# A change to a kernel

A Trainium2 kernel in raw Bass. Each change is traced through the code before it is run; then its result is given, and at the end why.

## The inputs

From the reference program:

~~~python
kernel_name = 'mk_macaron_d2_jaxref_r8_b773a1'
~~~

The reference program's inputs, by name, type and shape:

~~~text
L0_attn_x: float32 [8, 512, 256]
L0_attn_Wq: float32 [256, 256]
L0_attn_bq: float32 [256]
L0_attn_Wk: float32 [256, 256]
L0_attn_bk: float32 [256]
L0_attn_Wv: float32 [256, 256]
L0_attn_bv: float32 [256]
L0_attn_Wo: float32 [256, 256]
L0_attn_bo: float32 [256]
L0_ffn_gate_w: float32 [16, 256]
L0_ffn_sgate_w: float32 [1, 256]
L0_ffn_w13: float32 [16, 352, 256]
L0_ffn_w2: float32 [16, 256, 176]
L0_ffn_shared_gate_up_w: float32 [1408, 256]
L0_ffn_shared_down_w: float32 [256, 704]
L1_attn_S_n: float32 [2, 256]
L1_attn_W_Q: float32 [256, 256]
L1_attn_hh_b: float32 [256]
L1_attn_gn_weight: float32 [256]
L1_attn_gn_bias: float32 [256]
L1_ffn_W: float32 [256, 256]
L1_ffn_b: float32 [256]
L1_ffn_lora_A: float32 [8, 16, 256]
L1_ffn_lora_B: float32 [8, 256, 16]
L1_ffn_gate_w: float32 [8, 256]
L1_ffn_gate_b: float32 [8]
~~~

## The kernel

This version passes the check below. Parts that the changes do not touch are left out, as marked.

~~~python
from contextlib import ExitStack
import concourse.bass as bass
import numpy as np
from concourse import mybir
# ... lines 5 to 10 stand in the diff
P = 128
B, T, E = 8, 512, 256
TILES = T // P
KT = E // P
NE, TOPK = 16, 4
# ... lines 16 to 21 stand in the diff
ROWS = STACK + 3
LE, LK, R = 8, 2, 16
LR = LE * R
LCOLS = E + LR + LE
RD = 64
G, GC = 32, 8
# ... lines 28 to 30 left out
class Chain:
    def __init__(self, eng, sem, per, need):
        self.eng, self.sem, self.per, self.need = eng, sem, per, need
    def start(self, it):
        self.it, self.n = it, 0
    def step(self, ins, stand=None):
        self.n += 1
        ins.then_inc(self.sem, 1)
# ... lines 39 to 45 stand in the diff
        def sem(name):
            return ctx.enter_context(nc.semaphore(name))
        X = sb("X", [P, B * TILES, E])
        w13 = sb("w13", [P, KT, UNITS * 2 * I])
        w2 = sb("w2", [P, 2, UNITS * E])
# ... lines 51 to 60 left out
        bgate = sb("bgate", [P, LE])
        bmix = sb("bmix", [P, E])
        gnw = sb("gnw", [P, E])
        gnb = sb("gnb", [P, E])
        ident = sb("ident", [P, P])
# ... lines 66 to 72 stand in the diff
        mhalf = sb("mhalf", [P, G * TILES])
        stats = sb("stats", [P, TILES, 6])
        mv = sb("mv", [P, B * TILES, 2])
        mvb = sb("mvb", [P, TILES, 2])
        veps = sb("veps", [P, TILES])
# ... lines 78 to 89 stand in the diff
            if dt != F32:
                ap = ap.bitcast(dt)
            if len(shape) == 3:
                ap = ap.rearrange("p (a b) -> p a b", b=shape[2])
            if len(shape) == 4:
# ... lines 95 to 105 stand in the diff
        counted = []
        def sems(ph, names):
            made = {n: sem(f"{ph}_{n}") for n in names.split()}
# ... lines 109 to 118 stand in the diff
            eng.wait_ge(sem, n + 1)
        def stand(eng, sem, n):
            need(eng, sem, n)
            eng.sem_inc(s_stood, 1)
        def each_batch(eng):
            return eng.Fori(0, B)
        def ln_vector(v, s, b, with_stats=True):
            if with_stats:
                for j in range(TILES):
                    v.bn_stats(stats[:, j, :], X[:, b * TILES + j, :]).then_inc(s["stats"], 1)
                stand(v, s["stats"], (b + 1) * TILES)
                for j in range(TILES):
                    v.bn_aggr(mvb[:, j, :], stats[:, j, :]).then_inc(s["aggr"], 1)
                need(v, s["aggr"], (b + 1) * TILES)
                v.tensor_copy(mv[:, bass.ds(b * TILES, TILES), :], mvb[:, :, :]).then_inc(s["mv"], 1)
                need(v, s["rstd"], b + 1)
            need(v, s["xt"], b)
            for j in range(TILES):
                t = b * TILES + j
                v.tensor_scalar(xn[:, j, :], X[:, t, :], mv[:, t, 0:1], rstd[:, bass.ds(t, 1)],
                                ALU.subtract, ALU.mult).then_inc(s["xn"], 1)
        def ln_gpsimd(g, s, b):
# ... lines 141 to 143 left out
            g.tensor_tensor(rstd[:, bass.ds(b * TILES, TILES)], veps[:, :], mhalf[:, 0:TILES], ALU.pow).then_inc(s["rstd"], 1)
        def ln_tensor(t, s, b):
            need(t, s["xn"], (b + 1) * TILES)
            need(t, s["xnT"], b * KT)
            for k in range(KT):
                for j in range(TILES):
                    m = t.transpose(bank[k][:, j * P:(j + 1) * P], xn[:, j, k * P:(k + 1) * P], ident[:, :])
            m.then_inc(s["xt"], 1)
        def ln_scalar(a, s, b, natural=False):
            need(a, s["xt"], b + 1)
            need(a, s["prev"], b)
            for k in range(KT):
                if natural:
                    dst = xnT[:, k, :].rearrange("p (h t o) -> p h o t", h=2, o=2)
                    src = bank[k][:, :].rearrange("p (h o t) -> p h o t", h=2, o=2)
                else:
                    dst, src = xnT[:, k, :], bank[k][:, :]
                a.activation(dst, src, ACT.Copy).then_inc(s["xnT"], 1)
        used[0] = 0
        lg = part([P, TILES, NE + 1])
        lgs = part([P, TILES, NE])
        top8 = part([P, TILES, 8])
# ... lines 166 to 177 stand in the diff
                ln_tensor(t, s, b)
                need(t, s["xnT"], (b + 1) * KT)
                need(t, s["lg"], b)
                for j in range(TILES):
                    for k in range(KT):
# ... lines 183 to 199 stand in the diff
                need(v, s["prev"], b + 1)
                v.tensor_copy(lg[:, :, :], psL).then_inc(s["lg"], 1)
                stand(v, s["lg"], b + 1)
                for j in range(TILES):
                    ins = v.max(top8[:, j, :], lg[:, j, 0:NE])
                ch.step(ins, stand)
                for j in range(TILES):
# ... lines 207 to 307 stand in the diff
        qk = part([P, 2 * H, D])
        rc = part([P, 2 * H, D])
        rs = part([P, 2 * H, D])
        V = part([P, TILES, H, D + 1])
# ... lines 312 to 319 left out
        on, oT = xn, xnT
# ... lines 321 to 532 left out
        used[0] = 0
# ... lines 534 to 543 left out
        gT = part([LR, T])
        def lora_tensor(t, s):
            with each_batch(t) as b:
                ln_tensor(t, s, b)
                need(t, s["xnT"], (b + 1) * KT)
                need(t, s["x"], b * TILES)
                for j in range(TILES):
                    for k in range(KT):
                        m = t.matmul(bank[2 + j][:, 0:LCOLS], xnT[:, k, j * P:(j + 1) * P], wl[:, k, :],
                                     start=(k == 0), stop=(k == KT - 1))
                    m.then_inc(s["up"], 1)
                need(t, s["gated"], b + 1)
                for j in range(TILES):
                    m = t.transpose(bank[6][:, j * P:(j + 1) * P], gxa[:, j, :], ident[:, :])
                m.then_inc(s["tr"], 1)
                need(t, s["gT"], b + 1)
                for j in range(TILES):
                    m = t.matmul(bank[2 + j][:, 0:E], gT[:, j * P:(j + 1) * P], wlb[:, :], start=False, stop=True,
                                 skip_group_check=True)
                    m.then_inc(s["lora"], 1)
        def lora_scalar(a, s):
            with each_batch(a) as b:
                need(a, s["xt"], b + 1)
                need(a, s["up"], b * TILES)
                for k in range(KT):
                    a.activation(xnT[:, k, :], bank[k][:, :], ACT.Copy).then_inc(s["xnT"], 1)
                need(a, s["lg"], b + 1)
                a.activation(lex[:, :, :], ldiff[:, :, :], ACT.Exp).then_inc(s["ex"], 1)
                need(a, s["tr"], b + 1)
                a.activation(gT[:, :], bank[6][:, :], ACT.Copy).then_inc(s["gT"], 1)
        def lora_gpsimd(g, s):
            with each_batch(g) as b:
                ln_gpsimd(g, s, b)
        def lora_vector(v, s):
            ch = Chain(v, s["chain"], 11, need)
            with each_batch(v) as b:
# ... lines 580 to 582 left out
                for j in range(TILES):
                    ins = v.tensor_tensor(llg[:, j, :], bank[2 + j][:, E + LR:LCOLS], bgate[:, :], ALU.add)
                ch.step(ins, stand)
                for j in range(TILES):
                    ins = v.max(ltop[:, j, :], llg[:, j, :])
                ch.step(ins)
                v.tensor_tensor(ldiff[:, :, :], ltop[:, :, 1:2], ltop[:, :, 0:1], ALU.subtract).then_inc(s["lg"], 1)
                for j in range(TILES):
                    ins = v.max_index(lidx[:, j, :], ltop[:, j, :], llg[:, j, :])
                ch.step(ins)
# ... lines 593 to 599 stand in the diff
                ch.step(v.tensor_tensor(lgw[:, :, 1:2], lex[:, :, :], lgw[:, :, 0:1], ALU.mult))
                ch.step(v.tensor_tensor(loh[:, :, :, :], loh[:, :, :, :],
                                        lgw[:, :, :].unsqueeze(3).to_broadcast([P, TILES, LK, LE]), ALU.mult))
                ch.step(v.tensor_reduce(lgm[:, :, :], loh[:, :, :, :].rearrange("p j k e -> p j e k"), AX_X, ALU.add))
                for j in range(TILES):
                    ins = v.tensor_tensor(gxa[:, j, :].rearrange("p (e r) -> p e r", r=R),
                                          bank[2 + j][:, E:E + LR].rearrange("p (e r) -> p e r", r=R),
                                          lgm[:, j, :].unsqueeze(2).to_broadcast([P, LE, R]), ALU.mult)
                ins.then_inc(s["gated"], 1)
                for j in range(TILES):
                    ins = v.tensor_tensor(X[:, b * TILES + j, :], X[:, b * TILES + j, :], blh[:, :], ALU.add)
                ch.step(ins)
                for j in range(TILES):
                    t = b * TILES + j
                    need(v, s["lora"], t + 1)
                    v.scalar_tensor_tensor(out=X[:, t, :], in0=bank[2 + j][:, 0:E], scalar=0.5, in1=X[:, t, :],
                                           op0=ALU.mult, op1=ALU.add).then_inc(s["x"], 1)
                ch.end()
        used[0] = 0
# ... lines 619 to 656 left out
        def mix_vector(v):
            s = mi
            ch = Chain(v, s["chain"], 14, need)
            with each_batch(v) as b:
# ... lines 661 to 682 left out
                wide = [P, TILES * G, GC]
# ... lines 684 to 694 left out
                for c in range(KT):
                    for hf in range(2):
                        x = X[:, b * TILES + 2 * c + hf, :]
                        src = bank[6 + c][:, hf * E:(hf + 1) * E].rearrange("p (o t) -> p t o", o=2)
                        ins = v.tensor_tensor(x.rearrange("p (t o) -> p t o", o=2), x.rearrange("p (t o) -> p t o", o=2), src,
                                              ALU.add)
                    ins.then_inc(s["x"], 1)
                need(v, s["x"], (b + 1) * KT)
                ch.end()
# ... lines 704 to 712 stand in the diff
            for b in range(B):
                sp.dma_start(X[:, bass.ds(b * TILES, TILES), :].rearrange("p (h o) e -> p h (o e)", o=2), x[b]).then_inc(s_w["x"], 16)
# ... lines 715 to 727 stand in the diff
                sp.dma_start(o[b], X[:, bass.ds(b * TILES, TILES), :].rearrange("p (h o) e -> p h (o e)", o=2)).then_inc(s_out, 16)
# ... lines 729 to 734 stand in the diff
                g.dma_start(dst, d[name]).then_inc(s_w["const"], 16)
            g.dma_start(rope_a[:, :, :, :], d["rope_a"].rearrange("p (n s c) -> p n s c", n=TILES, s=2)).then_inc(s_w["const"], 16)
            g.dma_start(rope_m[:, :, :, :], d["rope_m"].rearrange("p (n s c) -> p n s c", n=TILES, s=2)).then_inc(s_w["const"], 16)
            for dst, name in BIASES:
                n = d[name].shape[0]
                g.dma_start(dst, d[name].rearrange("(a n) -> a n", a=1).to_broadcast([P, n])).then_inc(s_w["const"], 16)
            for dst, name in WEIGHTS:
                g.dma_start(dst[:, :, :], d[name].rearrange("(k p) n -> p k n", p=P)).then_inc(s_w["const"], 16)
# ... lines 743 to 803 stand in the diff
            v.wait_ge(s_w["x"], 16 * B)
            def close(ph, sem_x, n):
                need(v, sem_x, n)
# ... lines 807 to 816 stand in the diff
                elif ph == "mx":
# ... lines 818 to 832 stand in the diff
        cos = np.repeat(np.cos(ang), 2, -1)
        sin = np.stack([-np.sin(ang), np.sin(ang)], -1).reshape(cos.shape)
        return np.stack([cos, sin], -2).astype(np.float32)
    p, n = np.arange(P)[:, None], np.arange(TILES)[None, :]
# ... lines 837 to 839 left out
def kernel(**inputs):
# ... lines 841 to 861 left out
    host.update(tables())
    nc = _bacc.Bacc("TRN2", target_bir_lowering=False, num_devices=1)
    arrays, d = {}, {}
    for name, v in host.items():
# ... lines 866 to 871 stand in the diff
~~~

## The check

Each version is built for the chip and then run in the instruction-level simulator with its race detector on. The run must end, and the outputs must be finite and agree with the reference within bounds. A version can fail by a data race, a semaphore race, a deadlock, NaN or inf, wrong values, a read of memory that it has not written, or a refusal by the build. The simulator fills memory that was never written with NaN and refuses most reads of bytes that still belong to an earlier tile. The race detector takes semaphore waits and drains, with what follows from them, as order. Queue order serves between TensorE's matmuls and transposes, except in the row-tile case below; on another engine it does not order a compute instruction's write after an earlier compute instruction's read, whatever the distance. It also counts as data races, when nothing orders them, two engines on one PSUM bank and 32-partition quadrant, reads included; two matmuls from different row tiles of one tiling mode into one bank and quadrant; and two Pool instructions in which different Q7 cores both read or both write the same 16 partitions, the cores being counted from each operand's start partition. A wait on an engine's compute instruction covers its earlier compute instructions. Most reads of SBUF or PSUM bytes last written under another tensor's name are refused, padding included.

## Change 1, to the kernel above

~~~diff
--- before.py
+++ after.py
@@ -5,6 +5,7 @@
 F32 = mybir.dt.float32
 BF16 = mybir.dt.bfloat16
 U32 = mybir.dt.uint32
+I32 = mybir.dt.int32
 ALU = mybir.AluOpType
 ACT = mybir.ActivationFunctionType
 AX_X = mybir.AxisListType.X
@@ -16,6 +17,7 @@
 I = 176
 SH = 704 // I
 UNITS = NE + SH
+SLOT_TILES = B * T * TOPK // P + NE
 HK = I // 2
 H, D = 16, 16
 STACK = 6 * D
@@ -39,7 +41,7 @@
         (stand or self.need)(self.eng, self.sem, self.it * self.per + self.n)
     def end(self):
         assert self.n == self.per, self.n
-def build(nc, d, out):
+def build(nc, d, XS, YS, out):
     with ExitStack() as ctx:
         def sb(name, shape, dt=F32):
             return ctx.enter_context(nc.sbuf_tensor(name, shape, dt))[(slice(None),) * len(shape)]
@@ -66,7 +68,10 @@
         identb = sb("identb", [P, P], BF16)
         mask_qk = sb("mask_qk", [P, P], BF16)
         mask_kq = sb("mask_kq", [P, P], BF16)
-        iota16 = sb("iota16", [P, NE])
+        iota = sb("iota", [P, SLOT_TILES])
+        tri = sb("tri", [P, P], BF16)
+        ones = sb("ones", [P, P], BF16)
+        zeros = sb("zeros", [P, E])
         rope_a = sb("rope_a", [P, TILES, 2, D])
         rope_m = sb("rope_m", [P, TILES, 2, RD])
         epsc = sb("epsc", [P, G * TILES])
@@ -78,12 +83,11 @@
         rstd = sb("rstd", [P, B * TILES])
         xn = sb("xn", [P, TILES, E])
         xnT = sb("xnT", [P, KT, T])
-        ffn_coef = sb("ffn_coef", [P, B * TILES, UNITS])
         work = sb("work", [P, WORK])
         used = [0]
         def part(shape, dt=F32):
             n = int(np.prod(shape[1:]))
-            words = n if dt in (F32, U32) else (n + 1) // 2
+            words = n if dt in (F32, U32, I32) else (n + 1) // 2
             ap = work[0:shape[0], used[0]:used[0] + words]
             used[0] += words
             assert used[0] <= WORK, used[0]
@@ -95,11 +99,13 @@
                 ap = ap.rearrange("p (a b c) -> p a b c", b=shape[2], c=shape[3])
             return ap
         bank = [ctx.enter_context(nc.psum_tensor(f"bank{i}", [P, 512], F32))[:, :] for i in range(8)]
-        s_w = {n: sem(f"s_{n}") for n in ("x", "const", "ffn")}
+        s_w = {n: sem(f"s_{n}") for n in ("x", "const", "ffn", "slots")}
         s_init = sem("s_init")
         s_out = sem("s_out")
         s_pool = sem("s_pool")
         s_go = sem("s_go")
+        s_zero = sem("s_zero")
+        s_again = sem("s_again")
         s_stood = sem("s_stood")
         PHASES = ("f0", "at", "f1", "l0", "mx", "l1")
         done = {p: sem(f"done_{p}") for p in PHASES}
@@ -109,10 +115,12 @@
             counted.extend(made.values())
             return made
         PREP = "stats aggr mv veps rstd xn xt xnT prev"
-        ro = {p: sems(p + "r", PREP + " logits lg chain ex") for p in ("f0", "f1")}
-        un = {p: sems(p + "u", "xn xt xnT up act hid tr hT down acc") for p in ("f0", "f1")}
+        mo = sems("mo", PREP + " logits lg chain ex member count ichain ready sxn sfree gidx comb cchain "
+                  "u_xn u_xt u_xnT u_up u_act u_hid u_tr u_hT u_down u_acc "
+                  "ld0 ld1 ld2 ld3 r_tx r_xT r_up r_act r_hid r_tr r_hT r_down r_ys st0 st1 st2 st3")
+        dmas = [{n: sem(f"f{layer}_{n}") for n in ("scat", "gat0", "gat1")} for layer in range(2)]
         at = sems("at", PREP + " qk v qkb vb rot_c chain split tr qkT s mx m3 m3T m3s maxrow st pexp pv osb on onT oT wo tmp x")
-        lo = {p: sems(p, PREP + " up lg chain ex gated tr gT lora x") for p in ("l0", "l1")}
+        lo = sems("lo", PREP + " up lg chain ex gated tr gT lora x")
         mi = sems("mx", PREP + " up chain th ve rs tr x")
         block = ctx.enter_context(nc.Block())
         def need(eng, sem, n):
@@ -166,12 +174,38 @@
         idx8 = part([P, TILES, 8], U32)
         idxf = part([P, TILES, 8])
         ex = part([P, TILES, NE + 1])
+        exk = part([P, TILES, TOPK])
         den = part([P, TILES])
         rden = part([P, TILES])
         onehot = part([P, TILES, TOPK, NE])
+        chosen = part([P, B * TILES * TOPK, NE], BF16)
+        chosen4 = chosen.rearrange("p (t k) e -> p t k e", k=TOPK)
+        member = part([P, B * TILES, NE], BF16)
+        wk = part([P, B * TILES, TOPK])
+        wsh = part([P, B * TILES])
+        slot = part([P, B * TILES * TOPK], U32)
+        slots16 = part([P, 2, TILES * TOPK], U32)
+        tile_e = part([P, SLOT_TILES], I32)
+        ntile = part([P, 2, NE])
+        ntile_i = part([P, NE], I32)
         sg = part([P, 2, I])
         hid = part([P, 2, I])
         hT = part([HK, 2, 2 * P])
+        xT = part([P, 2, 2 * P])
+        region_a = used[0]
+        big = part([P, SLOT_TILES * NE])
+        region_a_end = used[0]
+        used[0] = region_a
+        xs = part([P, 4, E])
+        ys = part([P, 4, E])
+        used[0] = region_a_end
+        region_b = used[0]
+        tot = part([P, 2, B * TILES, NE])
+        pos = part([P, B * TILES, NE])
+        used[0] = region_b
+        xsc = part([P, 2, TILES, E])
+        used[0] = region_b
+        got = part([P, 2, TOPK, E])
         psL = bank[2][:, 0:TILES * 32].rearrange("p (j c) -> p j c", c=32)[:, :, 0:NE + 1]
         def router_tensor(t, s):
             with each_batch(t) as b:
@@ -183,17 +217,22 @@
                         m = t.matmul(bank[2][:, j * 32:j * 32 + NE + 1], xnT[:, k, j * P:(j + 1) * P],
                                      gates_w[:, k, :], start=(k == 0), stop=(k == KT - 1))
                 m.then_inc(s["prev"], 1)
+            need(t, s["member"], 1)
+            members = member.rearrange("p t e -> p (t e)")
+            t.matmul(bank[3][:, :], tri[:, :], members, start=True, stop=True)
+            t.matmul(bank[4][:, :], ones[:, :], members, start=True, stop=True).then_inc(s["count"], 1)
         def router_scalar(a, s):
             with each_batch(a) as b:
                 ln_scalar(a, s, b)
                 need(a, s["logits"], b + 1)
-                a.activation(ex[:, :, 0:NE], lgs[:, :, :], ACT.Exp).then_inc(s["ex"], 1)
+                a.activation(ex[:, :, 0:NE], lgs[:, :, :], ACT.Exp)
+                a.activation(exk[:, :, :], idxf[:, :, 0:TOPK], ACT.Exp)
                 a.activation(ex[:, :, NE:NE + 1], lg[:, :, NE:NE + 1], ACT.Exp, scale=-1.0).then_inc(s["ex"], 1)
         def router_gpsimd(g, s):
             with each_batch(g) as b:
                 ln_gpsimd(g, s, b)
         def router_vector(v, s):
-            ch = Chain(v, s["chain"], 12, need)
+            ch = Chain(v, s["chain"], 10, need)
             with each_batch(v) as b:
                 ch.start(b)
                 ln_vector(v, s, b)
@@ -207,101 +246,317 @@
                     ins = v.max_index(idx8[:, j, :], top8[:, j, :], lg[:, j, 0:NE])
                 ch.step(ins)
                 ch.step(v.tensor_copy(idxf[:, :, :], idx8[:, :, :]))
+                ch.step(v.tensor_tensor(
+                    chosen4[:, bass.ds(b * TILES, TILES), :, :],
+                    idxf[:, :, 0:TOPK].unsqueeze(3).to_broadcast([P, TILES, TOPK, NE]),
+                    iota[:, 0:NE].unsqueeze(1).unsqueeze(1).to_broadcast([P, TILES, TOPK, NE]), ALU.is_equal))
+                v.tensor_reduce(member[:, bass.ds(b * TILES, TILES), :],
+                                chosen4[:, bass.ds(b * TILES, TILES), :, :].rearrange("p j k e -> p j e k"), AX_X, ALU.max)
                 v.tensor_tensor(lgs[:, :, :], lg[:, :, 0:NE], top8[:, :, 0:1].to_broadcast([P, TILES, NE]),
+                                ALU.subtract)
+                v.tensor_tensor(idxf[:, :, 0:TOPK], top8[:, :, 0:TOPK], top8[:, :, 0:1].to_broadcast([P, TILES, TOPK]),
                                 ALU.subtract).then_inc(s["logits"], 1)
-                ch.step(v.tensor_tensor(
-                    onehot[:, :, :, :], idxf[:, :, 0:TOPK].unsqueeze(3).to_broadcast([P, TILES, TOPK, NE]),
-                    iota16[:, :].unsqueeze(1).unsqueeze(1).to_broadcast([P, TILES, TOPK, NE]), ALU.is_equal))
-                need(v, s["ex"], 2 * b + 2)
+                need(v, s["ex"], b + 1)
                 ch.step(v.tensor_reduce(den[:, :], ex[:, :, 0:NE], AX_X, ALU.add))
                 ch.step(v.reciprocal(rden[:, :], den[:, :]))
                 ch.step(v.tensor_scalar(rden[:, :], rden[:, :], 0.5, None, ALU.mult))
-                ch.step(v.tensor_tensor(lgs[:, :, :], ex[:, :, 0:NE],
-                                        rden[:, :].unsqueeze(2).to_broadcast([P, TILES, NE]), ALU.mult))
-                ch.step(v.tensor_tensor(onehot[:, :, :, :], onehot[:, :, :, :],
-                                        lgs[:, :, :].unsqueeze(2).to_broadcast([P, TILES, TOPK, NE]), ALU.mult))
-                v.tensor_reduce(ffn_coef[:, bass.ds(b * TILES, TILES), 0:NE],
-                                onehot[:, :, :, :].rearrange("p j k e -> p j e k"), AX_X, ALU.add)
+                v.tensor_tensor(wk[:, bass.ds(b * TILES, TILES), :], exk[:, :, :],
+                                rden[:, :].unsqueeze(2).to_broadcast([P, TILES, TOPK]), ALU.mult)
                 ch.step(v.tensor_scalar(den[:, :], ex[:, :, NE], 2.0, 2.0, ALU.mult, ALU.add))
                 ch.step(v.reciprocal(rden[:, :], den[:, :]))
-                ch.step(v.tensor_copy(ffn_coef[:, bass.ds(b * TILES, TILES), NE:UNITS],
-                                      rden[:, :].unsqueeze(2).to_broadcast([P, TILES, SH])))
+                ch.step(v.tensor_copy(wsh[:, bass.ds(b * TILES, TILES)], rden[:, :]))
                 ch.end()
+            v.tensor_copy(den[:, :], rden[:, :]).then_inc(s["member"], 1)
+            c = Chain(v, s["ichain"], 24, need)
+            c.start(0)
+            need(v, s["count"], 1)
+            c.step(v.tensor_copy(tot[:, 0].rearrange("p t e -> p (t e)"), bank[4][:, :]))
+            src, n = 0, 1
+            while n < B * TILES:
+                v.tensor_copy(tot[:, 1 - src, 0:n, :], tot[:, src, 0:n, :])
+                c.step(v.tensor_tensor(tot[:, 1 - src, n:, :], tot[:, src, n:, :], tot[:, src, 0:B * TILES - n, :], ALU.add))
+                src, n = 1 - src, 2 * n
+            flat = tot[:, 1 - src].rearrange("p t e -> p (t e)")
+            c.step(v.tensor_tensor(flat, tot[:, src].rearrange("p t e -> p (t e)"), bank[4][:, :], ALU.subtract))
+            c.step(v.tensor_tensor(pos.rearrange("p t e -> p (t e)"), flat, bank[3][:, :], ALU.add))
+            c.step(v.tensor_scalar(ntile_i[:, :], tot[:, src, B * TILES - 1, :], 1.0 / P,
+                                   (P - 1.0) / P - 0.5 + 0.5 / P, ALU.mult, ALU.add))
+            c.step(v.tensor_copy(ntile[:, 0, :], ntile_i[:, :]))
+            e_src, n = 0, 1
+            while n < NE:
+                v.tensor_copy(ntile[:, 1 - e_src, 0:n], ntile[:, e_src, 0:n])
+                c.step(v.tensor_tensor(ntile[:, 1 - e_src, n:], ntile[:, e_src, n:], ntile[:, e_src, 0:NE - n], ALU.add))
+                e_src, n = 1 - e_src, 2 * n
+            ends = ntile[:, e_src, :]
+            starts = ntile[:, 1 - e_src, :]
+            c.step(v.tensor_copy(starts, ntile_i[:, :]))
+            c.step(v.tensor_tensor(starts, ends, starts, ALU.subtract))
+            c.step(v.tensor_scalar(starts, starts, float(P), None, ALU.mult))
+            c.step(v.tensor_tensor(pos[:, :, :], pos[:, :, :], starts.unsqueeze(1).to_broadcast([P, B * TILES, NE]), ALU.add))
+            picked = big[:, 0:B * TILES * TOPK * NE].rearrange("p (t k e) -> p t k e", k=TOPK, e=NE)
+            c.step(v.tensor_tensor(picked, chosen4[:, :, :, :], pos[:, :, :].unsqueeze(2).to_broadcast([P, B * TILES, TOPK, NE]),
+                                   ALU.mult))
+            slotf = tot[:, 0].rearrange("p t e -> p (t e)")[:, 0:B * TILES * TOPK]
+            c.step(v.tensor_reduce(slotf, big[:, 0:B * TILES * TOPK * NE].rearrange("p (a e) -> p a e", e=NE), AX_X, ALU.add))
+            c.step(v.tensor_copy(slot[:, :], slotf))
+            table = big[0:1, :].rearrange("p (i e) -> p i e", e=NE)
+            wide = [1, SLOT_TILES, NE]
+            c.step(v.tensor_tensor(table, iota[0:1, :].unsqueeze(2).to_broadcast(wide), ends[0:1].unsqueeze(1).to_broadcast(wide),
+                                   ALU.is_ge))
+            tef = pos.rearrange("p t e -> p (t e)")[0:1, 0:SLOT_TILES]
+            c.step(v.tensor_reduce(tef, table, AX_X, ALU.add))
+            c.step(v.tensor_scalar(tile_e[0:1, :], tef, float(NE - 1), None, ALU.min))
+            c.end()
+            v.tensor_copy(den[:, :], rden[:, :]).then_inc(s["ready"], 1)
         AHEAD = 2
-        def unit_up(t, s, u, j, e):
-            need(t, s["hid"], u + 1)
+        NU = SH * TILES
+        HALF = B // 2
+        def shared_tensor(t, s, b):
+            need(t, s["u_xn"], (b + 1) * TILES)
+            need(t, s["u_xnT"], b * KT)
             for k in range(KT):
-                m = t.matmul(bank[2 + j % 2][:, 0:2 * I], xnT[:, k, j * P:(j + 1) * P],
-                             w13[:, k, bass.ds(e * (2 * I), 2 * I)], start=(k == 0), stop=(k == KT - 1))
-            m.then_inc(s["up"], 1)
-        def unit_tr(t, s, u, j):
-            need(t, s["hid"], u + 1 + AHEAD)
-            need(t, s["hT"], u + 1)
-            for c in range(2):
-                m = t.transpose(bank[4 + j % 2][0:HK, c * P:(c + 1) * P], hid[:, j % 2, c * HK:(c + 1) * HK],
-                                ident[:, :])
-            m.then_inc(s["tr"], 1)
-        def unit_down(t, s, u, j, e):
-            need(t, s["hT"], u + 1 + AHEAD)
-            need(t, s["acc"], u + 1)
-            for c in range(2):
-                m = t.matmul(bank[6 + j % 2][:, 0:E], hT[:, j % 2, c * P:(c + 1) * P],
-                             w2[0:HK, c, bass.ds(e * E, E)], start=(c == 0), stop=(c == 1))
-            m.then_inc(s["down"], 1)
-        def units_tensor(t, s):
-            with each_batch(t) as b:
-                ln_tensor(t, s, b)
-                stand(t, s["xnT"], (b + 1) * KT)
-                with t.Fori(0, UNITS) as e:
-                    u = (b * UNITS + e) * TILES
-                    for j in range(TILES + 2):
-                        if j < TILES:
-                            unit_up(t, s, u + j, j, e)
-                        if 1 <= j <= TILES:
-                            unit_tr(t, s, u + j - 1, j - 1)
-                        if j >= 2:
-                            unit_down(t, s, u + j - 2, j - 2, e)
-        def units_scalar(a, s):
-            a.sem_inc(s["hT"], AHEAD)
-            with each_batch(a) as b:
-                need(a, s["xt"], b + 1)
-                need(a, s["up"], b * UNITS * TILES)
+                for j in range(TILES):
+                    m = t.transpose(bank[k][:, j * P:(j + 1) * P], xn[:, j, k * P:(k + 1) * P], ident[:, :])
+            m.then_inc(s["u_xt"], 1)
+            need(t, s["u_xnT"], (b + 1) * KT)
+            for q in range(NU + 2):
+                if q < NU:
+                    e, j = NE + q // TILES, q % TILES
+                    need(t, s["u_hid"], b * NU + q + 1)
+                    for k in range(KT):
+                        m = t.matmul(bank[2 + q % 2][:, 0:2 * I], xnT[:, k, j * P:(j + 1) * P],
+                                     w13[:, k, e * 2 * I:(e + 1) * 2 * I], start=(k == 0), stop=(k == KT - 1))
+                    m.then_inc(s["u_up"], 1)
+                if 1 <= q <= NU:
+                    i = q - 1
+                    need(t, s["u_hid"], b * NU + i + 1 + AHEAD)
+                    need(t, s["u_hT"], b * NU + i + 1)
+                    for c in range(2):
+                        m = t.transpose(bank[4 + i % 2][0:HK, c * P:(c + 1) * P], hid[:, i % 2, c * HK:(c + 1) * HK], ident[:, :])
+                    m.then_inc(s["u_tr"], 1)
+                if q >= 2:
+                    i = q - 2
+                    e = NE + i // TILES
+                    need(t, s["u_hT"], b * NU + i + 1 + AHEAD)
+                    need(t, s["u_acc"], b * NU + i + 1)
+                    for c in range(2):
+                        m = t.matmul(bank[6 + i % 2][:, 0:E], hT[:, i % 2, c * P:(c + 1) * P], w2[0:HK, c, e * E:(e + 1) * E],
+                                     start=(c == 0), stop=(c == 1))
+                    m.then_inc(s["u_down"], 1)
+        def shared_scalar(a, s, b):
+            need(a, s["u_xt"], b + 1)
+            need(a, s["u_up"], b * NU)
+            for k in range(KT):
+                a.activation(xnT[:, k, :], bank[k][:, :], ACT.Copy).then_inc(s["u_xnT"], 1)
+            for q in range(NU + 1):
+                if q < NU:
+                    need(a, s["u_up"], b * NU + q + 1)
+                    need(a, s["u_hid"], b * NU + q + 1)
+                    a.activation(sg[:, q % 2, :], bank[2 + q % 2][:, 0:I], ACT.Silu).then_inc(s["u_act"], 1)
+                if q >= 1:
+                    i = q - 1
+                    need(a, s["u_tr"], b * NU + i + 1 + AHEAD)
+                    need(a, s["u_down"], b * NU + i + 1)
+                    a.activation(hT[:, i % 2, :], bank[4 + i % 2][0:HK, 0:2 * P], ACT.Copy).then_inc(s["u_hT"], 1)
+        def shared_vector(v, s, b, between):
+            need(v, s["u_xt"], b)
+            for j in range(TILES):
+                t = b * TILES + j
+                v.tensor_scalar(xn[:, j, :], X[:, t, :], mv[:, t, 0:1], rstd[:, bass.ds(t, 1)],
+                                ALU.subtract, ALU.mult).then_inc(s["u_xn"], 1)
+            for q in range(NU + 2):
+                if q < NU:
+                    need(v, s["u_act"], b * NU + q + 1)
+                    need(v, s["u_tr"], b * NU + q + 1)
+                    v.scalar_tensor_tensor(out=hid[:, q % 2, :], in0=sg[:, q % 2, :], scalar=wsh[:, bass.ds(b * TILES + q % TILES, 1)],
+                                           in1=bank[2 + q % 2][:, I:2 * I], op0=ALU.mult, op1=ALU.mult).then_inc(s["u_hid"], 1)
+                if q >= 2:
+                    i = q - 2
+                    t = b * TILES + i % TILES
+                    need(v, s["u_down"], b * NU + i + 1 + AHEAD)
+                    v.tensor_tensor(X[:, t, :], X[:, t, :], bank[6 + i % 2][:, 0:E], ALU.add).then_inc(s["u_acc"], 1)
+                    between(i)
+        def scatter_vector(v, s, b, h):
+            need(v, s["sfree"], b + 1)
+            v.tensor_copy(slots16[:, h, :], slot[:, bass.ds(b * TILES * TOPK, TILES * TOPK)])
+            for j in range(TILES):
+                t = b * TILES + j
+                ins = v.tensor_scalar(xsc[:, h, j, :], X[:, t, :], mv[:, t, 0:1], rstd[:, bass.ds(t, 1)], ALU.subtract, ALU.mult)
+            ins.then_inc(s["sxn"], 1)
+        def scatter_gpsimd(g, s, dma, b, h):
+            need(g, s["sxn"], b + 1)
+            g.sem_inc(s_stood, 1)
+            for j in range(TILES):
+                for k in range(TOPK):
+                    c = j * TOPK + k
+                    g.indirect_dma_start(XS[:, :], bass.IndirectOffsetOnAxis(slots16[:, h, c:c + 1], 0),
+                                         xsc[:, h, j, :], None).then_inc(dma["scat"], 16)
+            g.wait_ge(dma["scat"], (b + 1) * TILES * TOPK * 16)
+            g.sem_inc(s["sfree"], 1)
+        def gather_gpsimd(g, s, dma, tile, q):
+            need(g, s["comb"], tile + 1)
+            g.sem_inc(s_stood, 1)
+            for k in range(TOPK):
+                c = (q % (2 * TILES)) * TOPK + k
+                idx = slots16.rearrange("p a c -> p (a c)")[:, c:c + 1]
+                g.indirect_dma_start(got[:, q % 2, k, :], None, YS[:, :], bass.IndirectOffsetOnAxis(idx, 0)).then_inc(dma[f"gat{q % 2}"], 16)
+        def combine_vector(v, s, dma, ch, i, q):
+            tile = i * 2 * TILES + q
+            need(v, s["u_acc"], (i + HALF) * NU + 2 * q + 2 + AHEAD)
+            v.wait_ge(dma[f"gat{q % 2}"], (i * TILES + q // 2 + 1) * TOPK * 16)
+            for k in range(TOPK):
+                ins = v.scalar_tensor_tensor(out=X[:, tile, :], in0=got[:, q % 2, k, :], scalar=wk[:, tile, k:k + 1],
+                                             in1=X[:, tile, :], op0=ALU.mult, op1=ALU.add)
+                if k < TOPK - 1:
+                    ch.step(ins)
+            ins.then_inc(s["comb"], 1)
+            need(v, s["comb"], tile + 1 + AHEAD)
+        UNROLL = 4
+        def routed(eng, step):
+            for r in range(UNROLL):
+                step(0, r, lambda lag, r=r: 0 <= r - lag)
+            with eng.Fori(1, SLOT_TILES // UNROLL - 1) as n:
+                for r in range(UNROLL):
+                    step(n, r, lambda lag: True)
+            for r in range(UNROLL + 2):
+                n = SLOT_TILES // UNROLL - 1
+                step(n, r, lambda lag, r=r: r - lag < UNROLL)
+        def expert_of(t, i):
+            return t.value_load(tile_e[0:1, bass.ds(i, 1)], min_val=0, max_val=NE - 1)
+        def routed_tensor(t, s):
+            def turn(n, r):
+                i = n * UNROLL + r
+                need(t, s[f"ld{r % UNROLL}"], 16 * (n + r // UNROLL + 1))
+                need(t, s["r_xT"], i + 1)
                 for k in range(KT):
-                    a.activation(xnT[:, k, :], bank[k][:, :], ACT.Copy).then_inc(s["xnT"], 1)
-                with a.Fori(0, UNITS) as e:
-                    u = (b * UNITS + e) * TILES
-                    for j in range(TILES + 1):
-                        if j < TILES:
-                            need(a, s["up"], u + j + 1)
-                            need(a, s["hid"], u + j + 1)
-                            a.activation(sg[:, j % 2, :], bank[2 + j % 2][:, 0:I], ACT.Silu).then_inc(s["act"], 1)
-                        if j >= 1:
-                            i = j - 1
-                            need(a, s["tr"], u + i + 1 + AHEAD)
-                            need(a, s["down"], u + i + 1)
-                            a.activation(hT[:, i % 2, :], bank[4 + i % 2][0:HK, 0:2 * P], ACT.Copy).then_inc(s["hT"], 1)
-        def units_vector(v, s):
-            v.sem_inc(s["hid"], AHEAD)
-            v.sem_inc(s["acc"], AHEAD)
-            v.sem_inc(s["tr"], AHEAD)
-            v.sem_inc(s["down"], AHEAD)
-            with each_batch(v) as b:
-                ln_vector(v, s, b, with_stats=False)
-                with v.Fori(0, UNITS) as e:
-                    u = (b * UNITS + e) * TILES
-                    for j in range(TILES + 2):
-                        if j < TILES:
-                            need(v, s["act"], u + j + 1)
-                            need(v, s["tr"], u + j + 1)
-                            v.scalar_tensor_tensor(out=hid[:, j % 2, :], in0=sg[:, j % 2, :],
-                                                   scalar=ffn_coef[:, b * TILES + j, bass.ds(e, 1)],
-                                                   in1=bank[2 + j % 2][:, I:2 * I],
-                                                   op0=ALU.mult, op1=ALU.mult).then_inc(s["hid"], 1)
-                        if j >= 2:
-                            i = j - 2
-                            t = b * TILES + i
-                            need(v, s["down"], u + i + 1 + AHEAD)
-                            v.tensor_tensor(X[:, t, :], X[:, t, :], bank[6 + i % 2][:, 0:E], ALU.add).then_inc(s["acc"], 1)
+                    m = t.transpose(bank[r % 2][:, k * P:(k + 1) * P], xs[:, r % UNROLL, k * P:(k + 1) * P], ident[:, :])
+                m.then_inc(s["r_tx"], 1)
+            def step(n, r, has):
+                i = n * UNROLL + r
+                if has(-1):
+                    turn(n, r + 1)
+                if has(0):
+                    e = expert_of(t, i)
+                    need(t, s["r_xT"], i + 1 + AHEAD)
+                    need(t, s["r_hid"], i + 1)
+                    for k in range(KT):
+                        m = t.matmul(bank[2 + r % 2][:, 0:2 * I], xT[:, r % 2, k * P:(k + 1) * P],
+                                     w13[:, k, bass.ds(e * (2 * I), 2 * I)], start=(k == 0), stop=(k == KT - 1))
+                    m.then_inc(s["r_up"], 1)
+                if has(1):
+                    h = (r - 1) % 2
+                    need(t, s["r_hid"], i + AHEAD)
+                    need(t, s["r_hT"], i)
+                    for c in range(2):
+                        m = t.transpose(bank[4 + h][0:HK, c * P:(c + 1) * P], hid[:, h, c * HK:(c + 1) * HK], ident[:, :])
+                    m.then_inc(s["r_tr"], 1)
+                if has(2):
+                    h = r % 2
+                    e = expert_of(t, i - 2)
+                    need(t, s["r_hT"], i - 1 + AHEAD)
+                    need(t, s["r_ys"], i - 1)
+                    for c in range(2):
+                        m = t.matmul(bank[6 + h][:, 0:E], hT[:, h, c * P:(c + 1) * P], w2[0:HK, c, bass.ds(e * E, E)],
+                                     start=(c == 0), stop=(c == 1))
+                    m.then_inc(s["r_down"], 1)
+            need(t, s["u_acc"], HALF * NU + AHEAD)
+            turn(0, 0)
+            routed(t, step)
+        def routed_scalar(a, s):
+            def copy_x(n, r):
+                i = n * UNROLL + r
+                need(a, s["r_tx"], i + 1 + UNROLL)
+                need(a, s["r_up"], i + 1)
+                a.activation(xT[:, r % 2, :], bank[r % 2][:, 0:2 * P], ACT.Copy).then_inc(s["r_xT"], 1)
+            def step(n, r, has):
+                i = n * UNROLL + r
+                if has(-1):
+                    copy_x(n, r + 1)
+                if has(0):
+                    need(a, s["r_up"], i + 1 + AHEAD)
+                    need(a, s["r_hid"], i + 1)
+                    a.activation(sg[:, r % 2, :], bank[2 + r % 2][:, 0:I], ACT.Silu).then_inc(s["r_act"], 1)
+                if has(1):
+                    h = (r - 1) % 2
+                    need(a, s["r_tr"], i + AHEAD)
+                    need(a, s["r_down"], i)
+                    a.activation(hT[:, h, :], bank[4 + h][0:HK, 0:2 * P], ACT.Copy).then_inc(s["r_hT"], 1)
+            copy_x(0, 0)
+            routed(a, step)
+        def routed_vector(v, s):
+            def step(n, r, has):
+                i = n * UNROLL + r
+                if has(0):
+                    need(v, s["r_act"], i + 1)
+                    need(v, s["r_tr"], i + 1)
+                    v.tensor_tensor(hid[:, r % 2, :], sg[:, r % 2, :], bank[2 + r % 2][:, I:2 * I], ALU.mult).then_inc(s["r_hid"], 1)
+                if has(2):
+                    need(v, s["r_down"], i - 1 + AHEAD)
+                    need(v, s[f"st{(r - 2) % UNROLL}"], 16 * (n + (r - 2) // UNROLL))
+                    v.tensor_copy(ys[:, (r - 2) % UNROLL, :], bank[6 + r % 2][:, 0:E]).then_inc(s["r_ys"], 1)
+            routed(v, step)
+        def routed_sync(sp, s, dma):
+            def load(n, r):
+                i = n * UNROLL + r
+                need(sp, s["r_tx"], i + 1)
+                sp.dma_start(xs[:, r % UNROLL, :], XS[bass.ds(i * P, P), :]).then_inc(s[f"ld{r % UNROLL}"], 16)
+            def step(n, r, has):
+                i = n * UNROLL + r
+                if has(-2):
+                    load(n, r + 2)
+                if has(2):
+                    need(sp, s["r_ys"], i - 1 + AHEAD)
+                    sp.dma_start(YS[bass.ds((i - 2) * P, P), :], ys[:, (r - 2) % UNROLL, :]).then_inc(s[f"st{(r - 2) % UNROLL}"], 16)
+            sp.wait_ge(dma["scat"], 16 * B * TILES * TOPK)
+            load(0, 0)
+            load(0, 1)
+            routed(sp, step)
+        def moe_tensor(t, s):
+            router_tensor(t, s)
+            need(t, s["ready"], 1)
+            with t.Fori(0, HALF) as i:
+                shared_tensor(t, s, i)
+            routed_tensor(t, s)
+            need(t, s["r_ys"], SLOT_TILES + AHEAD)
+            with t.Fori(0, HALF) as i:
+                shared_tensor(t, s, i + HALF)
+        def moe_scalar(a, s):
+            router_scalar(a, s)
+            with a.Fori(0, HALF) as i:
+                shared_scalar(a, s, i)
+            routed_scalar(a, s)
+            with a.Fori(0, HALF) as i:
+                shared_scalar(a, s, i + HALF)
+        def moe_vector(v, s, dma):
+            for n in ("u_hid", "u_acc", "u_tr", "u_down", "u_hT", "r_hid", "r_ys", "r_tr", "r_down", "r_hT", "r_xT", "r_up",
+                      "comb", "sfree"):
+                v.sem_inc(s[n], AHEAD)
+            v.sem_inc(s["r_tx"], UNROLL)
+            router_vector(v, s)
+            with v.Fori(0, HALF) as i:
+                scatter_vector(v, s, 2 * i, 0)
+                shared_vector(v, s, i, lambda q: scatter_vector(v, s, 2 * i + 1, 1) if q == NU // 2 else None)
+            routed_vector(v, s)
+            ch = Chain(v, s["cchain"], 2 * TILES * (TOPK - 1), need)
+            with v.Fori(0, HALF) as i:
+                ch.start(i)
+                v.tensor_copy(slots16.rearrange("p a c -> p (a c)"),
+                              slot[:, bass.ds(i * 2 * TILES * TOPK, 2 * TILES * TOPK)]).then_inc(s["gidx"], 1)
+                shared_vector(v, s, i + HALF,
+                              lambda q: combine_vector(v, s, dma, ch, i, q // 2) if q % 2 else None)
+                ch.end()
+        def moe_gpsimd(g, s, dma):
+            router_gpsimd(g, s)
+            g.wait_ge(s_w["slots"], 16)
+            with g.Fori(0, HALF) as i:
+                for h in range(2):
+                    scatter_gpsimd(g, s, dma, 2 * i + h, h)
+            for r in range(UNROLL):
+                need(g, s[f"st{r}"], 16 * SLOT_TILES // UNROLL)
+            with g.Fori(0, HALF) as i:
+                need(g, s["gidx"], i + 1)
+                for q in range(2 * TILES):
+                    gather_gpsimd(g, s, dma, i * 2 * TILES + q, q)
         used[0] = 0
         QT, KTt = (w2[:, i, 0:H * T // 2].bitcast(BF16).rearrange("p (h t) -> p h t", t=T) for i in range(2))
         stk = part([P, 2 * H, STACK], BF16)
@@ -593,7 +848,7 @@
                 ch.step(v.tensor_copy(lidxf[:, :, :], lidx[:, :, :]))
                 ch.step(v.tensor_tensor(
                     loh[:, :, :, :], lidxf[:, :, 0:LK].unsqueeze(3).to_broadcast([P, TILES, LK, LE]),
-                    iota16[:, 0:LE].unsqueeze(1).unsqueeze(1).to_broadcast([P, TILES, LK, LE]), ALU.is_equal))
+                    iota[:, 0:LE].unsqueeze(1).unsqueeze(1).to_broadcast([P, TILES, LK, LE]), ALU.is_equal))
                 need(v, s["ex"], b + 1)
                 ch.step(v.tensor_scalar(ldiff[:, :, :], lex[:, :, :], 1.0, None, ALU.add))
                 ch.step(v.reciprocal(lgw[:, :, 0:1], ldiff[:, :, :]))
@@ -704,9 +959,14 @@
         INIT = 2
         mask_f = (hh[:, 0, 0:P], hh[:, 1, 0:P])
         BIASES = ((bqkv[:, :], "bqkv"), (bo[:, :], "bo"), (bl[:, :], "bl"), (bgate[:, :], "bgate"), (bmix[:, :], "bmix"),
-                  (gnw[:, :], "gnw"), (gnb[:, :], "gnb"), (iota16[:, :], "iota16"))
+                  (gnw[:, :], "gnw"), (gnb[:, :], "gnb"), (iota[:, :], "iota"))
         WEIGHTS = ((wqkv, "wqkv"), (wo, "wo"), (wl, "wl"), (wmix, "wmix"))
         CONSTS = 16 * (3 + 2 + len(BIASES) + len(WEIGHTS) + 1)
+        def restart(sp, s):
+            for c in s.values():
+                sp.sem_clear(c)
+                sp.sem_inc(c, 1)
+            sp.sem_inc(s_again, 1)
         @block.sync
         def _(sp):
             x = d["L0_attn_x"].rearrange("b (h p o) e -> b p h (o e)", h=2, o=2)
@@ -715,13 +975,21 @@
             for c in counted:
                 sp.sem_inc(c, 1)
             sp.sem_inc(s_go, 1)
+            sp.wait_ge(s_zero, 1)
+            sp.dma_start(XS.rearrange("(i p) e -> p i e", p=P), zeros[:, :].unsqueeze(1).to_broadcast([P, SLOT_TILES, E]))\
+              .then_inc(s_w["slots"], 16)
             for dst, name in ((gates_w, "gates_w"), (w13, "w13")):
                 sp.dma_start(dst[:, :, :], d[name].rearrange("(k p) n -> p k n", p=P)).then_inc(s_w["ffn"], 16)
             sp.dma_start(w2[0:HK, :, :], d["w2"].rearrange("(k p) n -> p k n", p=HK)).then_inc(s_w["ffn"], 16)
+            routed_sync(sp, mo, dmas[0])
             sp.wait_ge(done["f0"], 1)
+            restart(sp, mo)
             attn_sync(sp)
             sp.wait_ge(done["at"], 1)
             sp.dma_start(w2[0:HK, :, :], d["w2"].rearrange("(k p) n -> p k n", p=HK)).then_inc(s_w["ffn"], 16)
+            routed_sync(sp, mo, dmas[1])
+            sp.wait_ge(done["l0"], 1)
+            restart(sp, lo)
             sp.wait_ge(done["l1"], 1)
             o = out.rearrange("b (h p o) e -> b p h (o e)", h=2, o=2)
             for b in range(B):
@@ -729,6 +997,7 @@
             sp.wait_ge(s_out, 16 * B)
         @block.gpsimd
         def _(g):
+            g.memset(zeros[:, :], 0.0).then_inc(s_zero, 1)
             g.memset(epsc[:, :], EPS).then_inc(s_pool, 1)
             g.memset(mhalf[:, :], -0.5).then_inc(s_pool, 1)
             for dst, name in ((ident, "ident"), (mask_f[0], "mask_qk"), (mask_f[1], "mask_kq")):
@@ -743,61 +1012,63 @@
             g.dma_start(wlb[:, :], d["wlb"]).then_inc(s_w["const"], 16)
             g.wait_ge(s_pool, 2)
             g.wait_ge(s_go, 1)
-            router_gpsimd(g, ro["f0"])
+            moe_gpsimd(g, mo, dmas[0])
             g.wait_ge(done["f0"], 1)
             attn_gpsimd(g)
             g.wait_ge(done["at"], 1)
-            router_gpsimd(g, ro["f1"])
+            g.wait_ge(s_again, 1)
+            moe_gpsimd(g, mo, dmas[1])
             g.wait_ge(done["f1"], 1)
-            lora_gpsimd(g, lo["l0"])
+            lora_gpsimd(g, lo)
             g.wait_ge(done["l0"], 1)
             mix_gpsimd(g)
             g.wait_ge(done["mx"], 1)
-            lora_gpsimd(g, lo["l1"])
+            g.wait_ge(s_again, 2)
+            lora_gpsimd(g, lo)
         @block.scalar
         def _(a):
             a.wait_ge(s_go, 1)
-            router_scalar(a, ro["f0"])
-            units_scalar(a, un["f0"])
+            moe_scalar(a, mo)
             a.wait_ge(done["f0"], 1)
             attn_scalar(a)
             a.wait_ge(done["at"], 1)
-            router_scalar(a, ro["f1"])
-            units_scalar(a, un["f1"])
+            a.wait_ge(s_again, 1)
+            moe_scalar(a, mo)
             a.wait_ge(done["f1"], 1)
-            lora_scalar(a, lo["l0"])
+            lora_scalar(a, lo)
             a.wait_ge(done["l0"], 1)
             mix_scalar(a)
             a.wait_ge(done["mx"], 1)
-            lora_scalar(a, lo["l1"])
+            a.wait_ge(s_again, 2)
+            lora_scalar(a, lo)
         @block.tensor
         def _(t):
             t.wait_ge(s_w["const"], CONSTS)
             t.wait_ge(s_w["ffn"], 48)
             t.wait_ge(s_init, INIT)
             t.wait_ge(s_go, 1)
-            router_tensor(t, ro["f0"])
-            need(t, ro["f0"]["lg"], B)
-            units_tensor(t, un["f0"])
+            moe_tensor(t, mo)
             t.wait_ge(done["f0"], 1)
             attn_tensor(t)
             t.wait_ge(done["at"], 1)
-            router_tensor(t, ro["f1"])
-            need(t, ro["f1"]["lg"], B)
+            t.wait_ge(s_again, 1)
             t.wait_ge(s_w["ffn"], 64)
-            units_tensor(t, un["f1"])
+            moe_tensor(t, mo)
             t.wait_ge(done["f1"], 1)
-            lora_tensor(t, lo["l0"])
+            lora_tensor(t, lo)
             t.wait_ge(done["l0"], 1)
             mix_tensor(t)
             t.wait_ge(done["mx"], 1)
-            lora_tensor(t, lo["l1"])
+            t.wait_ge(s_again, 2)
+            lora_tensor(t, lo)
         @block.vector
         def _(v):
             v.wait_ge(s_w["const"], CONSTS)
             v.wait_ge(s_go, 1)
             v.tensor_copy(identb[:, :], ident[:, :])
             v.tensor_copy(mask_qk[:, :], mask_f[0])
+            v.memset(ones[:, :], 1.0)
+            v.tensor_scalar(tri[:, :], mask_f[0], 0.0, None, ALU.is_lt)
             v.tensor_copy(mask_kq[:, :], mask_f[1]).then_inc(s_init, 1)
             v.tensor_scalar(blh[:, :], bl[:, :], 0.5, None, ALU.mult).then_inc(s_init, 1)
             v.wait_ge(s_init, INIT)
@@ -807,10 +1078,12 @@
                 v.tensor_copy(stats[:, 0, 0:1], mv[:, 0, 0:1]).then_inc(done[ph], 1)
                 v.wait_ge(done[ph], 1)
             for ph in ("f0", "at", "f1", "l0", "mx", "l1"):
+                if ph in ("f1", "l1"):
+                    v.wait_ge(s_again, 1 if ph == "f1" else 2)
                 if ph in ("f0", "f1"):
-                    router_vector(v, ro[ph])
-                    units_vector(v, un[ph])
-                    close(ph, un[ph]["acc"], B * UNITS * TILES + AHEAD)
+                    moe_vector(v, mo, dmas[0 if ph == "f0" else 1])
+                    need(v, mo["comb"], B * TILES + AHEAD)
+                    close(ph, mo["u_acc"], B * NU + AHEAD)
                 elif ph == "at":
                     attn_vector(v)
                     close(ph, at["x"], B * TILES)
@@ -818,15 +1091,15 @@
                     mix_vector(v)
                     close(ph, mi["x"], B * KT)
                 else:
-                    lora_vector(v, lo[ph])
-                    close(ph, lo[ph]["x"], B * TILES)
+                    lora_vector(v, lo)
+                    close(ph, lo["x"], B * TILES)
 def tables():
     c = {}
     c["ident"] = np.eye(P, dtype=np.float32)
     q, k = np.arange(P)[:, None], np.arange(P)[None, :]
     c["mask_qk"] = np.where(k > q, np.float32(NEG), np.float32(0))
     c["mask_kq"] = np.ascontiguousarray(c["mask_qk"].T)
-    c["iota16"] = np.arange(NE, dtype=np.float32)
+    c["iota"] = np.arange(SLOT_TILES, dtype=np.float32)
     def rope(pos, dim):
         inv = (np.float32(1) / np.power(np.float32(10000.0), np.arange(0, dim, 2, dtype=np.float32) / np.float32(dim))).astype(np.float32)
         ang = pos.astype(np.float32)[..., None] * inv
@@ -866,6 +1139,7 @@
         arrays[f"in_{name}"] = _np.ascontiguousarray(v)
         d[name] = nc.dram_tensor(f"in_{name}", v.shape, _mybir.dt.from_np(v.dtype), kind="ExternalInput").ap()
     out = nc.dram_tensor("out_x", (B, T, E), F32, kind="ExternalOutput").ap()
-    build(nc, d, out)
+    XS, YS = (nc.dram_tensor(n, (SLOT_TILES * P, E), F32, kind="Internal").ap() for n in ("slots_in", "slots_out"))
+    build(nc, d, XS, YS, out)
     r = _run(nc, [arrays], core_ids=[0])
     return r.results[0]["out_x"]
~~~

### Trace

1. Hunks in order.
- `I32`, `SLOT_TILES` = 8·512·4/128+16 = 144; `build` gains DRAM `XS`, `YS`.
- `iota16` becomes `iota` [P,144]; `tri`, `ones`, `zeros` added; `ffn_coef` dropped.
- Semaphores: one set `mo` for both MoE layers, one `lo` for both LoRA phases, `dmas` per layer, plus `s_zero`, `s_again`, `slots`.
- New `work` parts; `big` under `xs`/`ys`; `tot`+`pos`, `xsc` and `got` overlaid.
- Router: membership, counts into banks 3 and 4, slot computation, `wk`, `wsh`.
- Dense expert loops become shared units, scatter, a routed pipeline, gather and combine.
- `restart` clears semaphores; engine programs rewired; `tri`/`ones` set up; tables and DRAM tensors added.

2. Router. Steps: max, max_index, idxf, chosen4, den, reciprocal, mult, den, reciprocal, wsh = 10, matching `Chain(..., 10, ...)`. `idxf` is overwritten after the chosen4 step waited on its reader. Scalar now increments `ex` once, on the third activation, and a wait on it covers the first two; `need(v, s["ex"], b + 1)` agrees. The next batch's `logits` comes after den steps that cover the `wk` read of `exk`. `wk` = exp(top−max)·0.5/sum, the old selected coefficient. No stale value remains.

3. Counting. `tri` is 1 where k>q, since mask is NEG there; as lhsT it gives strict prefixes. Its write precedes the `s_init` increment that TensorE waits on, and reads `mask_f[0]` before `v.wait_ge(s_init, INIT)` frees those bytes. Member is [P,512], one bank. The `member` increment sits on a later Vector copy, so it covers the reductions. Could `member` in bf16 be refused as low-precision? The op is `ALU.max` of 0/1, not an accumulation; the Trainium skill does not say what the builder checks.

4. Index chain. Steps: 1 copy, 5 doublings, flat, pos, ntile_i, ntile, 4 doublings, starts ×3, pos, picked, slotf, slot, table, tef, tile_e = 24, as declared. After 5 doublings src=1; `tot[1]` is inclusive, `tot[0]` exclusive, untouched totals come from bank 4. Each instruction takes one PSUM input. After 4 doublings e_src=0. Tile count is round(total/128 + 63.5/128): 128m gives m+0.496, 128m+1 gives m+0.504. That is the ceiling under round-to-nearest; the Trainium skill does not state the conversion's rounding. Total tiles at most 128+15 = 143 < 144.

5. Space. The MoE parts sum to 8448 words; `WORK` is in left-out lines, so its assert cannot be settled. Fixed buffers gain 512+256+256+1024 = 2048 B and lose 2560 B.

6. Overlays. Does `xsc` clobber `tot`/`pos` early? `c.end()` follows waits on slot and tef. `xs` loads start after `sp.wait_ge(dma["scat"], ...)`, which follows `sxn`, after the last `big` read. `got` is filled after gpsimd waited every `scat`. `tile_e` row 0 is written before `ready`, which TensorE awaits before `value_load`.

7. Scatter. XS zeroing waits `s_zero`; gpsimd waits `slots` 16 before scattering. `sfree` starts at 1+2; batch 2 needs 4, so batch 0's DMAs have landed before `slots16[:,0]` and `xsc[:,0]` are rewritten. Batch 2i is scattered in trip i and 2i+1 mid-trip, while shared adds touch batch i: trip 0 scatters 0 before shared 0, trip 1 scatters 2 with 3 following. Could the add overwrite X under the scatter's read? `u_down` follows `u_xn`, a later Vector instruction than the scatter's read. Slots are unique, so the sixteen concurrent indirect DMAs hit disjoint rows. SP's total is 16·128 = 2048, matching `16 * B * TILES * TOPK`. Unfilled XS rows hold zeros (finite stale rows in layer 1).

8. Shared units. NU=16. Up q waits u_hid ≥ q+2 with 3 at start, so hid 0..q−2 are done and bank 2+q%2 is free. Add 4 revisits add 0's X tile; `u_down` 4 follows `u_acc` with adds through 2 finished. `xnT` reuse waits for all previous ups (`u_up` has no head start).

9. Routed pipeline, i=4n+r. Load i: r_tx = 5+done ≥ i+2, so transposes through i−4 are done, fitting four `xs` slots. The `turn` wait is 16(n+r//4+1)+1, this slot's load. r_xT for turn leaves copies through i−2 done; `copy_x` leaves ups through i−2 done. Transpose i−1 has hid i−1 and hT copies through i−3; down i−2 has hT i−2 and ys through i−4. Store reuse: r=0 gives (−2)//4=−1, so 16(n−1)+1, the right number of previous stores; r=4 gives n. First block n=0, middle 1..34, last n=35 with r 0..5: loads end at 143, stores at 143. No cycle seen: every slot-reuse wait points to an earlier tile.

10. Halves meeting. TensorE waits `u_acc` 64+2 before the routed part and `r_ys` 144+2 after it. Bank 0/1 readers were awaited through `u_xnT`. `hid`, `sg`, `hT` reuse follows from these waits. Gpsimd waits each `st` for 16·144/4 = 576 (+1) before reading YS.

11. Combine. `comb` = 3+done ≥ tile+2 leaves tiles through tile−2 combined, so `got[q%2]` is free; at most one group per `gat` semaphore is in flight. The `gat` target (4i+q//2+1)·64 matches. At i=3 tiles 24..31 include batch 7, whose shared xn was already read; X[28] is combined after q=9, when its later shared adds still come. Addition commutes, and both `u_acc` and closing `comb` waits order the updates. `cchain`: 8·3 = 24. `slots16` is rewritten after all eight gathers were awaited.

12. Restart. Suspicion: does a clear overtake a wait or increment? `close` needs `comb` 34 and `u_acc` 130. Gpsimd's `st`, `gidx`, `comb` waits precede gathers that the combine awaits; scalar's last hT leads to `u_down`; ld and tx lead into routed outputs. SP then waits `done["f0"]`. The other four engines wait `s_again` before reusing `mo`, and Vector's AHEAD increments come after it. `lo` is cleared after `done["l0"]` and reused behind `s_again` 2; mx does not use it. The scatter/gather semaphores are per layer. `mo` holds 49 names, and the set count shrinks.

13. Weighing. No fault follows from the printed lines. The riskiest new access is the reuse of semaphores by `restart`, closed by `sp.wait_ge(done["f0"], 1)` and `s_again`; next is the indirect scatter into XS, closed by unique slots and the full `scat` wait. Remaining doubt: unseen `WORK`, conversion rounding, and treatment of concurrent indirect writes. The forecast is a pass.

Verdict before the run: it passes the check (chance of passing: 77 in 100).

### Result

The version passed the check.

## Why change 1 passed

A near version failed with a semaphore race:

~~~text
SemaphoreRace: PE (I-2999) waits for semaphore $151 mo_ld >= 17, which can be met by SP (I-179) (incremented it to 17) and also by SP (I-185) (incremented it to 65): on hardware the wait may pass after either.
~~~

From that version to this one (the hunks that bear on the fault; 13 others are left out):

~~~diff
--- before.py
+++ after.py
@@ -116,8 +116,8 @@
             return made
         PREP = "stats aggr mv veps rstd xn xt xnT prev"
-        mo = sems("mo", PREP + " logits lg chain ex member count ichain ready sxn sfree scat gidx gat comb cchain "
+        mo = sems("mo", PREP + " logits lg chain ex member count ichain ready sxn sfree gidx comb cchain "
                   "u_xn u_xt u_xnT u_up u_act u_hid u_tr u_hT u_down u_acc "
-                  "ld r_tx r_xT r_up r_act r_hid r_tr r_hT r_down r_ys stored")
-        software = (mo["scat"], mo["gat"])
+                  "ld0 ld1 ld2 ld3 r_tx r_xT r_up r_act r_hid r_tr r_hT r_down r_ys st0 st1 st2 st3")
+        dmas = [{n: sem(f"f{layer}_{n}") for n in ("scat", "gat0", "gat1")} for layer in range(2)]
         at = sems("at", PREP + " qk v qkb vb rot_c chain split tr qkT s mx m3 m3T m3s maxrow st pexp pv osb on onT oT wo tmp x")
         lo = sems("lo", PREP + " up lg chain ex gated tr gT lora x")
@@ -409,26 +411,29 @@
                     ch.step(ins)
             ins.then_inc(s["comb"], 1)
+            need(v, s["comb"], tile + 1 + AHEAD)
         UNROLL = 4
         def routed(eng, step):
             for r in range(UNROLL):
-                step(r, r, lambda lag, r=r: 0 <= r - lag)
+                step(0, r, lambda lag, r=r: 0 <= r - lag)
             with eng.Fori(1, SLOT_TILES // UNROLL - 1) as n:
                 for r in range(UNROLL):
-                    step(n * UNROLL + r, r, lambda lag: True)
+                    step(n, r, lambda lag: True)
             for r in range(UNROLL + 2):
-                s = SLOT_TILES - UNROLL + r
-                step(s, s % UNROLL, lambda lag, s=s: s - lag < SLOT_TILES)
+                n = SLOT_TILES // UNROLL - 1
+                step(n, r, lambda lag, r=r: r - lag < UNROLL)
         def expert_of(t, i):
             return t.value_load(tile_e[0:1, bass.ds(i, 1)], min_val=0, max_val=NE - 1)
         def routed_tensor(t, s):
-            def turn(i, r):
-                need(t, s["ld"], 16 * (i + 1))
+            def turn(n, r):
+                i = n * UNROLL + r
+                need(t, s[f"ld{r % UNROLL}"], 16 * (n + r // UNROLL + 1))
                 need(t, s["r_xT"], i + 1)
                 for k in range(KT):
-                    m = t.transpose(bank[r % 2][:, k * P:(k + 1) * P], xs[:, r, k * P:(k + 1) * P], ident[:, :])
+                    m = t.transpose(bank[r % 2][:, k * P:(k + 1) * P], xs[:, r % UNROLL, k * P:(k + 1) * P], ident[:, :])
                 m.then_inc(s["r_tx"], 1)
-            def step(i, r, has):
+            def step(n, r, has):
+                i = n * UNROLL + r
                 if has(-1):
-                    turn(i + 1, (r + 1) % UNROLL)
+                    turn(n, r + 1)
                 if has(0):
                     e = expert_of(t, i)
@@ -485,20 +493,22 @@
                 if has(2):
                     need(v, s["r_down"], i - 1 + AHEAD)
-                    need(v, s["stored"], 16 * (i - 1))
-                    v.tensor_copy(ys[:, (r + 2) % UNROLL, :], bank[6 + r % 2][:, 0:E]).then_inc(s["r_ys"], 1)
+                    need(v, s[f"st{(r - 2) % UNROLL}"], 16 * (n + (r - 2) // UNROLL))
+                    v.tensor_copy(ys[:, (r - 2) % UNROLL, :], bank[6 + r % 2][:, 0:E]).then_inc(s["r_ys"], 1)
             routed(v, step)
-        def routed_sync(sp, s):
-            def load(i, r):
+        def routed_sync(sp, s, dma):
+            def load(n, r):
+                i = n * UNROLL + r
                 need(sp, s["r_tx"], i + 1)
-                sp.dma_start(xs[:, r % UNROLL, :], XS[bass.ds(i * P, P), :]).then_inc(s["ld"], 16)
-            def step(i, r, has):
+                sp.dma_start(xs[:, r % UNROLL, :], XS[bass.ds(i * P, P), :]).then_inc(s[f"ld{r % UNROLL}"], 16)
+            def step(n, r, has):
+                i = n * UNROLL + r
                 if has(-2):
-                    load(i + 2, r + 2)
+                    load(n, r + 2)
                 if has(2):
                     need(sp, s["r_ys"], i - 1 + AHEAD)
-                    sp.dma_start(YS[bass.ds((i - 2) * P, P), :], ys[:, (r + 2) % UNROLL, :]).then_inc(s["stored"], 16)
-            sp.wait_ge(s["scat"], 16 * B * TILES * TOPK)
+                    sp.dma_start(YS[bass.ds((i - 2) * P, P), :], ys[:, (r - 2) % UNROLL, :]).then_inc(s[f"st{(r - 2) % UNROLL}"], 16)
+            sp.wait_ge(dma["scat"], 16 * B * TILES * TOPK)
             load(0, 0)
-            load(1, 1)
+            load(0, 1)
             routed(sp, step)
         def moe_tensor(t, s):
~~~

The likeliest place to break was the routed load pipeline. `r_tx` starts at 1 + 4 = 5 and load i waits `need(sp, s["r_tx"], i + 1)`, so loads 0 to 3 may all be in flight.

In the near version all loads incremented one `mo_ld`. The message says PE's wait for `>= 17` can be met by I-179 (to 17) or by I-185 (to 65 = 1 + 4·16, likely the fourth load). The value therefore does not show that load 0 has landed. The Trainium skill's DMA page states the same rule: two DMAs in flight must not share a semaphore whose partial count is waited on; use one per in-flight slot.

The passing version increments `s[f"ld{r % UNROLL}"]`, and TensorE waits 16(n + r//4 + 1) + 1 on it. Load 4, the next on `ld0`, needs `r_tx` ≥ 6, so transpose 0 must be done, and that follows TensorE's wait for `ld0` ≥ 17. Only one load per semaphore is in flight.

The stores are split likewise: Vector waits `s[f"st{(r - 2) % UNROLL}"]` before refilling that `ys` slot, and the next store there needs the resulting `r_ys`. The old shared `stored` had the same shape; no message printed names it.

The trace in hindsight. Step 9 decided it: "transposes through i−4 are done" together with "this slot's load" gives one load in flight per `ld` semaphore. It drew only the slot conclusion, "fitting four `xs` slots", and did not say that the semaphore wait became unambiguous. Step 11 argued one group in flight for the gathers. Step 13 ranked `restart` and the scatter as the riskiest accesses, while the near version's run failed at the loads.

Recounts agree: 24 index steps, 8448 words, 576 per `st` semaphore, 49 names in `mo`.

Step 5 rested on left-out `WORK`; the pass settles that it fits. Step 4's rounding and step 3's member reduction are settled for the builder and simulator only; a chip was not run.

To carry over. When a DMA loop is given several buffers in flight, check that each in-flight slot that is waited for by itself has its own semaphore, and that the next DMA on it is issued only after the consumer's wait on the previous one, or after the previous one has landed.
